# A change to a kernel

A Trainium2 kernel in raw Bass. Each change is traced through the code before it is run; then its result is given, and at the end why.

## The inputs

From the reference program:

~~~python
kernel_name = 'mk_gnn_preln_d2_gnn_r8_29ce80'
~~~

The reference program's inputs, by name, type and shape:

~~~text
x: float32 [12500, 32]
src: int32 [412500]
dst: int32 [412500]
edge_attr_2: float32 [412500, 2]
edge_type_16: int32 [412500]
edge_weight1: float32 [412500, 1]
L0_gnn_weight: float32 [4, 4, 32, 32]
L1_gnn_weight: float32 [8, 32, 32]
L1_gnn_w_comp: float32 [16, 8]
~~~

## The kernel

This version passes the check below. Parts that the changes do not touch are left out, as marked.

~~~python
from contextlib import ExitStack
import numpy as np
import concourse.bass as bass
from concourse import mybir
ALU = mybir.AluOpType
ACT = mybir.ActivationFunctionType
AX = mybir.AxisListType.X
F32 = mybir.dt.float32
I32 = mybir.dt.int32
BF16 = mybir.dt.bfloat16
P = 128
FEAT = 32
# ... lines 13 to 18 left out
TILES = -(-NODES // P)
LAST_ROWS = NODES - (TILES - 1) * P
GROUP = 7
GROUPS = TILES // GROUP
# ... lines 23 to 34 left out
STAGE_CHUNKS = 14
STAGE_COLS = EDGES // P // STAGE_CHUNKS
STAGED = P * STAGE_CHUNKS * STAGE_COLS
TAIL_COLS = (PADDED - STAGED) // P
TAIL_ROWS, TAIL_REST = divmod(EDGES - STAGED, TAIL_COLS)
assert TAIL_COLS * P + STAGED == PADDED and STAGE_CHUNKS == GROUPS
# ... lines 41 to 46 left out
NODE_ROWS = TILES * P
# ... lines 48 to 63 left out
def gnn_kernel(nc, x, src, dst, edge_attr, edge_type, edge_weight, w_basis, w_rel, w_comp, out):
    records = nc.dram_tensor("records", [PADDED + 1, REC], I32)
    h_table = nc.dram_tensor("h_table", [NODE_ROWS, FEAT], F32)
# ... lines 67 to 71 left out
    with ExitStack() as ctx:
# ... lines 73 to 92 left out
        prepare(nc, x, src, dst, edge_attr, edge_type, edge_weight, w_basis, w_rel, w_comp,
                records, sums, accs, x_sb, ident, w1_sb, w2_sb, node_id, last_edge, local_id,
                group_base, eps_sb, spare_row, ident_b, in_order, lower, fours, limits,
                h_table, placed)
        ordered_scatter_loop(nc, in_order, records, h_table, placed, starts, accs, ident, ident_b, w1_sb,
                             spare_row, fours, limits)
        any_order_loop(nc, 1, in_order, records, h_table, accs, ident, w1_sb, spare_row, lower)
# ... lines 100 to 149 left out
def table_rows(nc, act, ln, ps_t, ps_w, ht, rows_sb, eps_sb, table, j, h, first, more,
# ... lines 151 to 159 left out
    for k in range(GROUP):
# ... lines 161 to 167 left out
        act.dma_start(
            bass.AP(table, n * P * words, [[words, P], [1, words]]),
            rows_sb[:, k, 0:words]).then_inc(stored[k], 16)
def prepare(nc, x, src, dst, edge_attr, edge_type, edge_weight, w_basis, w_rel, w_comp,
            records, sums, accs, x_sb, ident, w1_sb, w2_sb, node_id, last_edge, local_id,
            group_base, eps_sb, spare_row, ident_b, in_order, lower, fours, limits,
                h_table, placed):
    with ExitStack() as ctx:
# ... lines 176 to 216 left out
        span_dst = sb("span_dst", [P, 2, GROUP, SPAN], I32)
        inside = sb("inside", [P, 2, GROUP])
        upto = sb("upto", [P, 1 + TILES])
        shift = sb("shift", [P, P])
        wrap = sb("wrap", [P, P])
        has = sb("has", [P, TILES])
        edge = sb("edge", [P, 2, TILES])
        quarter = sb("quarter", [P, 2, TILES])
        row = sb("row", [P, 2, TILES])
        spare = sb("spare", [P, 2, TILES])
        first_row = sb("first_row", [P, TILES], I32)
        h_all = sb("h_all", [P, TILES * FEAT])
        place_row = sb("place_row", [P, 2, GROUP], I32)
        place_h = sb("place_h", [P, 2, GROUP, FEAT])
        dst_all = sb("dst_all", [P, ORDER_COLS + 1], I32)
        falls = sb("falls", [P, ORDER_COLS])
        n_falls = sb("n_falls", [P, 1])
        ones = sb("ones", [P, P])
        ordered = sb("ordered", [P, 1])
        wr_sb = sb("wr_sb", [BASES, 2 * RELS, FEAT])
        wct = sb("wct", [BASES, RELS])
        wct_pad = sb("wct_pad", [BASES, 2, P])
        ps_spans, ps_a, ps_b = ps("ps_spans"), ps("ps_a"), ps("ps_b")
        x_pad, x_in, w_in = sem("x_pad"), sem("x_in"), sem("w_in")
        raw_in = [sem(f"raw_in{i}") for i in range(2)]
        rec_out = [sem(f"rec_out{i}") for i in range(2)]
        rec_zero, rec_made = sem("rec_zero"), sem("rec_made")
        tail_zero, tail_in, tail_made, tail_out = sem("tail_zero"), sem("tail_in"), sem("tail_made"), sem("tail_out")
        const_step, ident_ready = sem("const_step"), sem("ident_ready")
        ln_step, var_ready, std_ready, h_ready = sem("ln_step"), sem("var_ready"), sem("std_ready"), sem("h_ready")
        h_stored = sem("h_stored")
        zero_ready, acc_zeroed = sem("zero_ready"), sem("acc_zeroed")
        spans_marked, spans_counted = sem("spans_marked"), sem("spans_counted")
        wrel_ready, setup, search = sem("wrel_ready"), sem("setup"), sem("search")
        idx_ready, span_used = sem("idx_ready"), sem("span_used")
        span_got = [sem(f"span_got{i}") for i in range(2)]
        before_ready = sem("before_ready")
        pool_waited = sem("pool_waited")
        inside_step = sem("inside_step")
        counted = sem("counted")
        order_set, order_in, order_step, order_ready = sem("order_set"), sem("order_in"), sem("order_step"), sem("order_ready")
        h_kept, place_zeroed, place_ready = sem("h_kept"), sem("place_zeroed"), sem("place_ready")
        placed_out = [sem(f"placed_out{h}") for h in range(2)]
        raw = [(raw_dst, dst, 1), (raw_src, src, 1), (raw_type, edge_type, 1),
               (raw_attr, edge_attr, 2), (raw_norm, edge_weight, 1)]
        tail = [(t_dst, dst, 1), (t_src, src, 1), (t_type, edge_type, 1), (t_attr, edge_attr, 2),
                (t_norm, edge_weight, 1)]
        with nc.Block() as block:
            @block.sync
            def _(sp):
                sp.wait_ge(order_set, 1)
                sp.dma_start(dst_all[0:ORDER_PARTS - 1, :],
                             bass.AP(dst.tensor, 0, [[ORDER_COLS, ORDER_PARTS - 1], [1, ORDER_COLS + 1]])
                             ).then_inc(order_in, 16)
                sp.dma_start(dst_all[ORDER_PARTS - 1:ORDER_PARTS, 0:ORDER_COLS],
                             bass.AP(dst.tensor, (ORDER_PARTS - 1) * ORDER_COLS, [[ORDER_COLS, 1], [1, ORDER_COLS]])
                             ).then_inc(order_in, 16)
                whole = (TILES - 1) * P
                sp.wait_ge(x_pad, 1)
                sp.dma_start(x_sb[:, 0:(TILES - 1) * FEAT].rearrange("p (t f) -> p t f", f=FEAT),
                             x[0:whole, :].rearrange("(t p) f -> p t f", p=P)).then_inc(x_in, 16)
                sp.dma_start(x_sb[0:LAST_ROWS, (TILES - 1) * FEAT:], x[whole:NODES, :]).then_inc(x_in, 16)
                for v in range(GRID):
                    sp.dma_start(w1_sb[FEAT * v:FEAT * v + FEAT, :].rearrange("i (u o) -> i u o", o=FEAT),
                                 w_basis[:, v, :, :].rearrange("u i o -> i u o")).then_inc(w_in, 16)
                sp.dma_start(wr_sb[:], bass.AP(w_rel.tensor, 0, [[FEAT, BASES], [BASES * FEAT, 2 * RELS], [1, FEAT]])
                             ).then_inc(w_in, 16)
                with nc.allow_non_contiguous_dma("128 words"):
                    sp.dma_start(wct[:], w_comp.rearrange("r b -> b r")).then_inc(w_in, 16)
                def load(c, h):
                    for tile, array, width in raw:
                        n = width * STAGE_COLS
                        sp.dma_start(tile[:, h, :], bass.AP(array.tensor, c * n, [[n * STAGE_CHUNKS, P], [1, n]])
                                     ).then_inc(raw_in[h], 16)
                def store(c, h):
                    sp.wait_ge(rec_made, c + 1)
                    n = REC * STAGE_COLS
                    sp.dma_start(bass.AP(records, REC + c * n, [[n * STAGE_CHUNKS, P], [1, n]]),
                                 rec[:, h, :, :].rearrange("p e r -> p (e r)")).then_inc(rec_out[h], 16)
                load(0, 0)
                load(1, 1)
                with sp.Fori(0, STAGE_CHUNKS // 2 - 1) as i:
                    for h in range(2):
                        store(2 * i + h, h)
                        load(2 * i + h + 2, h)
                for h in range(2):
                    store(STAGE_CHUNKS - 2 + h, h)
                sp.wait_ge(h_kept, GROUPS)
                sp.dma_start(bass.AP(h_table, 0, [[FEAT, P], [P * FEAT, TILES], [1, FEAT]]),
                             h_all[:].rearrange("p (t f) -> p t f", f=FEAT)).then_inc(h_stored, 16)
                sp.wait_ge(tail_zero, 5)
                for tile, array, width in tail:
                    n = width * TAIL_COLS
                    sp.dma_start(tile[0:TAIL_ROWS, :], bass.AP(array.tensor, width * STAGED, [[n, TAIL_ROWS], [1, n]])
                                 ).then_inc(tail_in, 16)
                    sp.dma_start(tile[TAIL_ROWS:TAIL_ROWS + 1, 0:width * TAIL_REST],
                                 bass.AP(array.tensor, width * STAGED + TAIL_ROWS * n, [[n, 1], [1, width * TAIL_REST]])
                                 ).then_inc(tail_in, 16)
                sp.wait_ge(tail_made, 8)
                sp.dma_start(bass.AP(records, REC * (STAGED + 1), [[REC * TAIL_COLS, P], [1, REC * TAIL_COLS]]),
                             t_rec[:, :, :].rearrange("p e r -> p (e r)")).then_inc(tail_out, 16)
                sp.dma_start(bass.AP(records, 0, [[REC, 1], [1, REC]]), lead[:]).then_inc(tail_out, 16)
                sp.dma_start(bass.AP(sums, PADDED * FEAT, [[FEAT, 1], [1, FEAT]]), zeros[:]).then_inc(tail_out, 16)
                sp.wait_ge(tail_out, 48)
                sp.wait_ge(h_stored, 16)
                for h in range(2):
                    sp.wait_ge(rec_out[h], 16 * (STAGE_CHUNKS // 2))
            @block.gpsimd
            def _(pool):
                nc.gpsimd.memset(ident[:], 0.0).then_inc(const_step, 1)
                nc.gpsimd.memset(shift[:], 0.0).then_inc(const_step, 1)
                nc.gpsimd.memset(wrap[:], 0.0).then_inc(const_step, 1)
                nc.gpsimd.memset(fours[:], 0.0).then_inc(const_step, 1)
                nc.gpsimd.memset(lower[:], 1.0).then_inc(const_step, 1)
                pool.wait_ge(const_step, 5)
                for half in range(2):
                    nc.gpsimd.iota(fours[half * P // 2:(half + 1) * P // 2, half:half + 1].bitcast(I32),
                                   pattern=[[0, 1]], base=(127 + 64) << 23, channel_multiplier=-(2 << 23)
                                   ).then_inc(const_step, 1)
                    pool.wait_ge(const_step, 6 + half)
                nc.gpsimd.affine_select(out=ident[:], in_=ident[:], compare_op=ALU.not_equal, fill=1.0,
                                        base=0, pattern=[[-1, P]], channel_multiplier=1)
                nc.gpsimd.affine_select(out=shift[:], in_=shift[:], compare_op=ALU.not_equal, fill=1.0,
                                        base=1, pattern=[[-1, P]], channel_multiplier=1)
                nc.gpsimd.affine_select(out=wrap[:], in_=wrap[:], compare_op=ALU.not_equal, fill=1.0,
                                        base=1 - P, pattern=[[-1, P]], channel_multiplier=1)
                nc.gpsimd.iota(id_int[:], pattern=[[P, TILES]], base=0, channel_multiplier=1)
                nc.gpsimd.iota(column[:], pattern=[[1, P]], base=0, channel_multiplier=0)
                nc.gpsimd.iota(tile_base[:], pattern=[[P, TILES]], base=0, channel_multiplier=0)
                nc.gpsimd.iota(local_int[:], pattern=[[1, GROUP * P]], base=0, channel_multiplier=0)
                nc.gpsimd.iota(spare_int[:], pattern=[[0, 1]], base=NODE_ROWS, channel_multiplier=1)
                nc.gpsimd.affine_select(out=lower[:], in_=lower[:], compare_op=ALU.is_gt, fill=0.0,
                                        base=0, pattern=[[-1, P]], channel_multiplier=1)
                nc.gpsimd.iota(base_int[:], pattern=[[-GROUP * P, GROUPS]], base=0,
                               channel_multiplier=0).then_inc(ident_ready, 1)
                nc.gpsimd.memset(rec[:].rearrange("p a e r -> p (a e r)"), 0).then_inc(rec_zero, 1)
                spans = dst.rearrange("(s e) -> s e", e=SPAN)
                def fetch(i, h, first):
                    pool.wait_ge(idx_ready, 2 * i + h + 1)
                    if not first:
                        pool.wait_ge(span_used, 2 * i + h - 1)
                    pool.sem_inc(pool_waited, 1)
                    for k in range(GROUP):
                        pool.indirect_dma_start(
                            out=span_dst[:, h, k, :], out_offset=None, in_=spans,
                            in_offset=bass.IndirectOffsetOnAxis(ap=span_idx[:, h, k:k + 1], axis=0)
                        ).then_inc(span_got[h], 16)
                def place(i, h):
                    pool.wait_ge(place_ready, 2 * i + h + 1)
                    pool.sem_inc(pool_waited, 1)
                    for k in range(GROUP):
                        pool.indirect_dma_start(
                            out=placed.ap(), out_offset=bass.IndirectOffsetOnAxis(ap=place_row[:, h, k:k + 1], axis=0),
                            in_=place_h[:, h, k, :], in_offset=None).then_inc(placed_out[h], 16)
                fetch(0, 0, True)
                fetch(0, 1, True)
                with pool.Fori(1, GROUPS // 2) as i:
                    for h in range(2):
                        fetch(i, h, False)
                nc.gpsimd.memset(t_dst[:], NODES).then_inc(tail_zero, 1)
                for tile in (t_src, t_type, t_attr, t_norm):
                    nc.gpsimd.memset(tile[:], 0).then_inc(tail_zero, 1)
                nc.gpsimd.memset(t_rec[:].rearrange("p e r -> p (e r)"), 0).then_inc(tail_made, 1)
                nc.gpsimd.memset(lead[:], -1).then_inc(tail_made, 1)
                nc.gpsimd.memset(zeros[:], 0.0).then_inc(tail_made, 1)
                pool.wait_ge(tail_made, 3)
                pool.wait_ge(tail_in, 160)
                nc.gpsimd.tensor_copy(t_rec[:, :, R_DST], t_dst[:]).then_inc(tail_made, 1)
                nc.gpsimd.tensor_copy(t_rec[:, :, R_SRC], t_src[:]).then_inc(tail_made, 1)
                nc.gpsimd.tensor_copy(t_rec[:, :, R_TYPE], t_type[:]).then_inc(tail_made, 1)
                nc.gpsimd.tensor_copy(t_rec[:].bitcast(F32)[:, :, R_ATTR:R_ATTR + 2],
                                      t_attr[:].rearrange("p (e a) -> p e a", a=2)).then_inc(tail_made, 1)
                nc.gpsimd.tensor_copy(t_rec[:].bitcast(F32)[:, :, R_NORM], t_norm[:]).then_inc(tail_made, 1)
                pool.wait_ge(place_zeroed, 16 * ZERO_STORES)
                with pool.Fori(0, GROUPS // 2) as i:
                    for h in range(2):
                        place(i, h)
                for h in range(2):
                    pool.wait_ge(placed_out[h], 16 * GROUP * (GROUPS // 2))
            @block.vector
            def _(dve):
                nc.vector.memset(x_sb[:, (TILES - 1) * FEAT:], 0.0).then_inc(x_pad, 1)
                nc.vector.memset(ones[:], 1.0)
                nc.vector.memset(ones_b[:], 1.0)
                nc.vector.memset(dst_all[:, ORDER_COLS:], NODES).then_inc(order_set, 1)
                nc.vector.memset(eps_sb[:], EPS).then_inc(setup, 1)
                nc.vector.memset(upto[:, 0:1], 0.0).then_inc(setup, 1)
                nc.vector.memset(wct_pad[:].rearrange("b a c -> b (a c)"), 0.0).then_inc(setup, 1)
                nc.vector.memset(zero_rows[:], 0.0).then_inc(zero_ready, 1)
                dve.wait_ge(setup, 3)
                dve.wait_ge(ident_ready, 1)
                nc.vector.tensor_copy(node_id[:], id_int[:]).then_inc(setup, 1)
                nc.vector.tensor_copy(local_id[:], local_int[:]).then_inc(setup, 1)
                nc.vector.tensor_copy(spare_row[:], spare_int[:])
                nc.vector.tensor_copy(ident_b[:], ident[:])
                nc.vector.tensor_scalar(limits[:], fours[:], 2.0, None, ALU.mult)
                nc.vector.tensor_copy(group_base[:], base_int[:]).then_inc(setup, 1)
                dve.wait_ge(order_in, 32)
                firsts = dst_all[0:ORDER_PARTS, 0:ORDER_COLS].rearrange("p (s e) -> p s e", e=SPAN)[:, :, 0]
                nc.vector.tensor_scalar(first_lo[0:ORDER_PARTS, :], firsts, P - 1, None, ALU.bitwise_and)
                nc.vector.tensor_scalar(first_hi[0:ORDER_PARTS, :], firsts, -P, None, ALU.bitwise_and
                                        ).then_inc(spans_marked, 1)
                dve.wait_ge(spans_marked, 1)
                wide = [ORDER_PARTS, PART_SPANS, P]
                nc.vector.tensor_tensor(not_past[0:ORDER_PARTS, :, :], first_lo[0:ORDER_PARTS, :].unsqueeze(2).to_broadcast(wide),
                                        column[0:ORDER_PARTS, :].unsqueeze(1).to_broadcast(wide), ALU.is_le)
                wide = [ORDER_PARTS, PART_SPANS, TILES]
                hi = first_hi[0:ORDER_PARTS, :].unsqueeze(2).to_broadcast(wide)
                bases = tile_base[0:ORDER_PARTS, :].unsqueeze(1).to_broadcast(wide)
                nc.vector.tensor_tensor(in_tile[0:ORDER_PARTS, :, :], hi, bases, ALU.is_equal)
                nc.vector.tensor_tensor(in_lower[0:ORDER_PARTS, :, :], hi, bases, ALU.is_lt).then_inc(spans_marked, 1)
                nc.vector.tensor_tensor(falls[0:ORDER_PARTS, :], dst_all[0:ORDER_PARTS, 1:],
                                        dst_all[0:ORDER_PARTS, 0:ORDER_COLS], ALU.is_lt).then_inc(order_step, 1)
                dve.wait_ge(order_step, 1)
                nc.vector.tensor_reduce(n_falls[0:ORDER_PARTS, :], falls[0:ORDER_PARTS, :], AX, ALU.add
                                        ).then_inc(order_step, 1)
                dve.wait_ge(spans_counted, 1)
                nc.vector.tensor_scalar(span_no[:], ps_spans[:, 0:TILES], -1.0, 0.0, ALU.add, ALU.max).then_inc(search, 1)
                dve.wait_ge(search, 1)
                nc.vector.tensor_scalar(span_base[:], span_no[:], float(SPAN), None, ALU.mult).then_inc(search, 1)
                def indices(i, h):
                    nodes = bass.ds((2 * i + h) * GROUP, GROUP)
                    nc.vector.tensor_copy(ids[:, h, :], node_id[:, nodes])
                    nc.vector.tensor_copy(span_idx[:, h, :], span_no[:, nodes]).then_inc(idx_ready, 1)
                indices(0, 0)
                indices(0, 1)
                dve.wait_ge(w_in, 96)
                for par in range(2):
                    last = nc.vector.tensor_copy(
                        wct_pad[:, par, :].rearrange("b (g q r) -> b g q r", g=4, q=2)[:, :, par, :],
                        wct[:].unsqueeze(1).to_broadcast([BASES, 4, RELS]))
                last.then_inc(setup, 1)
                dve.wait_ge(x_in, 32)
                def normalise(j, h, first):
                    if not first:
                        dve.wait_ge(h_kept, j - 1)
                    ln_group(nc, dve, ln, x_sb[:, bass.ds(j * GCOLS, GCOLS)], j, h, ln_step,
                             var_ready, std_ready, h_ready)
                dve.wait_ge(wrel_ready, 1)
                nc.vector.tensor_copy(w2_sb[:], ps_a[:]).then_inc(setup, 1)
                dve.wait_ge(setup, 8)
                dve.wait_ge(rec_zero, 1)
                def make(i, h, first):
                    dve.wait_ge(raw_in[h], 80 * i + 80)
                    if not first:
                        dve.wait_ge(rec_out[h], 16 * i)
                    r = rec[:, h, :, :]
                    rf = r.bitcast(F32)
                    nc.vector.tensor_copy(r[:, :, R_DST], raw_dst[:, h, :])
                    nc.vector.tensor_copy(r[:, :, R_SRC], raw_src[:, h, :])
                    nc.vector.tensor_copy(r[:, :, R_TYPE], raw_type[:, h, :])
                    nc.vector.tensor_copy(rf[:, :, R_ATTR:R_ATTR + 2],
                                          raw_attr[:, h, :].rearrange("p (e a) -> p e a", a=2))
# ... lines 470 to 476 stand in the diff
                    for k in range(GROUP):
                        last = nc.vector.tensor_scalar(
                            hits[:], span_dst[:, h, k, :], ids[:, h, k:k + 1], 0.0, ALU.is_le, ALU.add,
                            accum_out=inside[:, h, k:k + 1])
                        if k < GROUP - 1:
                            last.then_inc(inside_step, 1)
                            dve.wait_ge(inside_step, j * (GROUP - 1) + k + 1)
                    last.then_inc(span_used, 1)
                    dve.wait_ge(span_used, j + 1)
                    nc.vector.tensor_tensor(upto[:, bass.ds(1 + j * GROUP, GROUP)], inside[:, h, :],
                                            span_base[:, bass.ds(j * GROUP, GROUP)], ALU.add).then_inc(counted, 1)
                with dve.Fori(1, GROUPS // 2) as i:
                    for h in range(2):
                        count_inside(i - 1, h)
# ... lines 491 to 497 stand in the diff
                dve.wait_ge(before_ready, 1)
                dve.wait_ge(order_ready, 1)
                nc.vector.tensor_scalar(ordered[:], ps_a[:, 0:1], 0.0, None, ALU.is_equal)
                nc.vector.tensor_scalar(in_order[:], ps_a[0:1, 0:1], 0.0, None, ALU.is_equal)
                nc.vector.memset(limits[0:P // 2, 1:2], 2.0 ** 120)
                nc.vector.tensor_tensor(has[:], upto[:, 1:], ps_b[:, 0:TILES], ALU.is_gt)
                nc.vector.tensor_copy(edge[:, 0, :], ps_b[:, 0:TILES])
                nc.vector.memset(spare[:, 1, :], float(PADDED))
                nc.vector.tensor_scalar(spare[:, 0, :], node_id[:], float(PADDED), None, ALU.add)
                nc.vector.tensor_scalar(edge[:, 1, :], upto[:, 1:], -1.0, None, ALU.add).then_inc(counted, 1)
                dve.wait_ge(counted, GROUPS + 1)
                nc.vector.tensor_scalar(quarter[:], edge[:], float(QEDGES), None, ALU.is_ge)
                nc.vector.scalar_tensor_tensor(out=row[:], in0=edge[:], scalar=float(QUARTERS), in1=spare[:],
                                               op0=ALU.mult, op1=ALU.subtract).then_inc(counted, 1)
                for q in range(2, QUARTERS):
                    dve.wait_ge(counted, GROUPS + q)
                    nc.vector.scalar_tensor_tensor(out=quarter[:], in0=edge[:], scalar=float(q * QEDGES), in1=quarter[:],
                                                   op0=ALU.is_ge, op1=ALU.add).then_inc(counted, 1)
                dve.wait_ge(counted, GROUPS + QUARTERS)
                nc.vector.scalar_tensor_tensor(out=row[:], in0=quarter[:], scalar=-float(QUARTERS * QEDGES - 1),
                                               in1=row[:], op0=ALU.mult, op1=ALU.add).then_inc(counted, 1)
                dve.wait_ge(counted, GROUPS + QUARTERS + 1)
                nc.vector.scalar_tensor_tensor(out=row[:], in0=row[:], scalar=ordered[:, 0:1],
                                               in1=has[:].unsqueeze(1).to_broadcast([P, 2, TILES]),
                                               op0=ALU.mult, op1=ALU.mult).then_inc(counted, 1)
                dve.wait_ge(counted, GROUPS + QUARTERS + 2)
                nc.vector.tensor_tensor(first_row[:], row[:, 0, :], spare[:, 0, :], ALU.add)
                nc.vector.tensor_tensor(last_edge[:], row[:, 1, :], spare[:, 1, :], ALU.add).then_inc(counted, 1)
                dve.wait_ge(counted, GROUPS + QUARTERS + 3)
                dve.wait_ge(h_kept, GROUPS)
                def fill(i, h, first):
                    j = 2 * i + h
                    if not first:
                        dve.wait_ge(placed_out[h], 16 * GROUP * i)
                    nc.vector.tensor_copy(place_row[:, h, :], first_row[:, bass.ds(j * GROUP, GROUP)])
                    nc.vector.tensor_copy(place_h[:, h, :, :].rearrange("p t f -> p (t f)"),
# ... lines 534 to 542 stand in the diff
                act.wait_ge(x_in, 32)
                act.wait_ge(order_in, 32)
                act.wait_ge(setup, 1)
                def zero_rows_of(z):
                    act.dma_start(bass.AP(placed, z * (P * ZERO_WORDS), [[ZERO_WORDS, P], [1, ZERO_WORDS]]), zero_rows[:]
                                  ).then_inc(place_zeroed, 16)
                def keep_h(j, h):
                    act.wait_ge(h_ready, j + 1)
                    nc.scalar.copy(h_all[:, bass.ds(j * GCOLS, GCOLS)], ln["h"][:, h, :]).then_inc(h_kept, 1)
                with act.Fori(0, GROUPS // 2) as i:
                    for h in range(2):
                        j = 2 * i + h
                        root(nc, act, ln, eps_sb, j, h, var_ready, std_ready)
                        keep_h(j, h)
                        for n in range(GROUP_STORES):
                            zero_rows_of(j * GROUP_STORES + n)
                for z in range(GROUPS * GROUP_STORES, ZERO_STORES):
                    zero_rows_of(z)
                for acc in accs:
                    for n in range(ACC_PARTS):
                        act.dma_start(bass.AP(acc, n * PART_WORDS, [[ACC_WORDS, P], [1, PART_WORDS]]),
                                      zero_rows[:, 0:PART_WORDS]).then_inc(acc_zeroed, 16)
                act.wait_ge(acc_zeroed, 16 * COPIES * ACC_PARTS)
            @block.tensor
            def _(pe):
                pe.wait_ge(ident_ready, 1)
                pe.wait_ge(spans_marked, 2)
                for r in range(PART_SPANS):
                    nc.tensor.matmul(ps_spans[:, 0:TILES], not_past[0:ORDER_PARTS, r, :], in_tile[0:ORDER_PARTS, r, :],
                                     start=(r == 0), stop=False)
                    mm = nc.tensor.matmul(ps_spans[:, 0:TILES], ones_b[0:ORDER_PARTS, :], in_lower[0:ORDER_PARTS, r, :],
                                          start=False, stop=(r == PART_SPANS - 1))
                mm.then_inc(spans_counted, 1)
                pe.wait_ge(setup, 7)
                pe.wait_ge(w_in, 96)
                wr = wr_sb[:].rearrange("b (r q) o -> b q r o", q=2)
                nc.tensor.matmul(ps_a[:], wct_pad[:, 0, :], wr[:, 0, :, :], start=True, stop=False)
                nc.tensor.matmul(ps_a[:], wct_pad[:, 1, :], wr[:, 1, :, :], start=False, stop=True
                                 ).then_inc(wrel_ready, 1)
                pe.wait_ge(setup, 8)
                pe.wait_ge(order_step, 2)
                nc.tensor.matmul(ps_a[:, 0:1], ones[0:ORDER_PARTS, :], n_falls[0:ORDER_PARTS, :], start=True, stop=True
                                 ).then_inc(order_ready, 1)
                pe.wait_ge(counted, GROUPS)
                nc.tensor.matmul(ps_b[:, 0:TILES], shift[:], upto[:, 1:], start=True, stop=False)
                nc.tensor.matmul(ps_b[:, 0:TILES], wrap[:], upto[:, 0:TILES], start=False, stop=True
                                 ).then_inc(before_ready, 1)
        nc.clear_and_free_semaphores(sems)
        nc.all_engine_barrier()
def group_first(group):
    group(0, 0, True)
    group(1, 1, True)
def from_block(t, n):
    return not isinstance(t, int) or t >= n
def ordered_scatter_loop(nc, in_order, records, h_table, placed, starts, accs, ident, ident_b, w1_sb, spare_row,
                         fours, limits):
    groups = TILES_PER_BLOCK // COPY_SET
    ROW = FEAT + 2
    with ExitStack() as ctx:
        def sb(name, shape, dt=F32):
            return ctx.enter_context(nc.sbuf_tensor(f"{name}_s", shape, dt))
        def ps(name):
            return ctx.enter_context(nc.psum_tensor(f"{name}_s", [P, BLOCK], F32))
        def sem(name):
            return ctx.enter_context(nc.semaphore(f"{name}_s"))
        rec = sb("rec", [P, 2, QUARTERS, PER_PART + 1, REC], I32)
        h_in = sb("h_in", [P, 2, PER_PART, QUARTERS * FEAT])
        goes_on = sb("goes_on", [P, 2, PER_PART, QUARTERS * FEAT], BF16)
        keep = sb("keep", [P, 2, BLOCK])
        running = sb("running", [P, 2, BLOCK])
        start_col = sb("start_col", [P, 1])
        start_int = sb("start_int", [QUARTERS, 1], I32)
        start_row = sb("start_row", [QUARTERS, FEAT])
        source = sb("source", [P, 2, TILES_PER_BLOCK])
        part_of = sb("part_of", [P, 2, TILES_PER_BLOCK], I32)
        source_b = sb("source_b", [P, 2, 2, TILES_PER_BLOCK], BF16)
        scaled = sb("scaled", [P, TILES_PER_BLOCK, 2])
        centre_int = sb("centre_int", [P, GRID], I32)
        centre = sb("centre", [P, GRID])
# ... lines 622 to 647 left out
        def each_block(eng, work):
# ... lines 649 to 651 left out
            with eng.Fori(2, BLOCKS // 2 - 1) as i:
# ... lines 653 to 658 left out
        with nc.Block() as block:
            @block.sync
            def _(sp):
                with sp.If(sp.value_load(in_order[0:1, 0:1]) > 0):
                    def load(t, h):
                        sp.dma_start(
                            rec[:, h, :, :, :].rearrange("p q e r -> p q (e r)"),
                            bass.AP(records, t * (BLOCK * REC),
                                    [[PER_PART * REC, P], [QEDGES * REC, QUARTERS], [1, (PER_PART + 1) * REC]])
                        ).then_inc(rec_in[h], 16)
                        words = TILES_PER_BLOCK * FEAT
                        sp.dma_start(h_in[:, h, :, :].rearrange("p e c -> p (e c)"),
                                     bass.AP(placed, t * (P * words), [[words, P], [1, words]])).then_inc(placed_in[h], 16)
                    def reload(i, h):
                        t = 2 * i + h
                        if has_next(t, 2):
                            sp.wait_ge(prepared, t + 1)
                            sp.wait_ge(placed_turned, t + 1)
                            load(t + 2, h)
                    load(0, 0)
                    load(1, 1)
                    each_block(sp, reload)
            @block.gpsimd
            def _(pool):
                with pool.If(pool.value_load(in_order[0:1, 0:1]) > 0):
                    nc.gpsimd.iota(centre_int[:], pattern=[[1, GRID]], base=0, channel_multiplier=0).then_inc(setup, 1)
                    with nc.allow_non_contiguous_dma("four words"):
                        pool.dma_start(start_int[:], bass.AP(records, REC + R_DST, [[QEDGES * REC, QUARTERS], [1, 1]])
                                       ).then_inc(start_in, 16)
                    pool.wait_ge(start_in, 16)
                    pool.indirect_dma_start(out=start_row[:], out_offset=None, in_=h_table.ap(),
# ... lines 690 to 694 left out
                    with nc.allow_non_contiguous_dma("128 words"):
                        pool.dma_start(start_col[:], bass.AP(starts, 0, [[1, P], [1, 1]])).then_inc(start_in, 16)
# ... lines 697 to 976 left out
def ordered_edge_loop(nc, in_order, records, table, sums, ident, ident_b):
    with ExitStack() as ctx:
# ... lines 979 to 1003 left out
        with nc.Block() as block:
            @block.sync
            def _(sp):
                with sp.If(sp.value_load(in_order[0:1, 0:1]) > 0):
                    def load(t, h):
                        sp.dma_start(
                            rec[:, h, :, :, :].rearrange("p q e r -> p q (e r)"),
                            bass.AP(records, t * (BLOCK * REC),
                                    [[PER_PART * REC, P], [QEDGES * REC, QUARTERS], [1, (PER_PART + 1) * REC]])
                        ).then_inc(rec_in[h], 16)
                    def store(t, h):
                        sp.wait_ge(sum_ready, t + 1)
                        words = TILES_PER_BLOCK * FEAT
                        sp.dma_start(bass.AP(sums, t * (P * words), [[words, P], [1, words]]), turned_sb[:, h, :]
                                     ).then_inc(stored[h], 16)
                    load(0, 0)
                    load(1, 1)
                    with sp.Fori(0, BLOCKS // 2 - 1) as i:
                        for h in range(2):
                            t = 2 * i + h
                            sp.wait_ge(weighed_ready, t + 1)
                            load(t + 2, h)
                            store(t, h)
                    for h in range(2):
                        store(BLOCKS - 2 + h, h)
# ... lines 1029 to 1031 left out
            def _(pool):
                with pool.If(pool.value_load(in_order[0:1, 0:1]) > 0):
# ... lines 1034 to 1046 left out
                    with pool.Fori(1, BLOCKS // 2) as i:
# ... lines 1048 to 1050 left out
            def _(dve):
                with dve.If(dve.value_load(in_order[0:1, 0:1]) > 0):
# ... lines 1053 to 1097 left out
                    with dve.Fori(1, BLOCKS // 2 - 1) as i:
# ... lines 1099 to 1106 left out
            def _(pe):
                with pe.If(pe.value_load(in_order[0:1, 0:1]) > 0):
# ... lines 1109 to 1135 left out
                    with pe.Fori(1, BLOCKS // 2) as i:
# ... lines 1137 to 1139 left out
            def _(act):
                with act.If(act.value_load(in_order[0:1, 0:1]) > 0):
# ... lines 1142 to 1153 left out
                    with act.Fori(1, BLOCKS // 2) as i:
                        for h in range(2):
                            copies(i, h, False)
def any_order_loop(nc, layer, in_order, records, table, accs, ident, w1_sb, spare_row, lower):
    groups = TILES_PER_BLOCK // COPY_SET
    with ExitStack() as ctx:
# ... lines 1160 to 1198 left out
        with nc.Block() as block:
            @block.sync
            def _(sp):
                with sp.If(sp.value_load(in_order[0:1, 0:1]) == 0):
                    def load(t, h):
                        sp.dma_start(
                            rec[:, h, :, :, :].rearrange("p q e r -> p q (e r)"),
                            bass.AP(records, t * (BLOCK * REC) + REC,
                                    [[PER_PART * REC, P], [QEDGES * REC, QUARTERS], [1, PER_PART * REC]])
                        ).then_inc(rec_in[h], 16)
                    load(0, 0)
                    load(1, 1)
                    with sp.Fori(0, BLOCKS // 2 - 1) as i:
                        for h in range(2):
                            sp.wait_ge(prepared, 2 * i + h + 1)
                            load(2 * i + h + 2, h)
            @block.gpsimd
            def _(pool):
                with pool.If(pool.value_load(in_order[0:1, 0:1]) == 0):
# ... lines 1218 to 1250 left out
                    with pool.Fori(1, BLOCKS // 2 - 1) as i:
# ... lines 1252 to 1259 left out
            def _(dve):
                with dve.If(dve.value_load(in_order[0:1, 0:1]) == 0):
# ... lines 1262 to 1374 left out
                    with dve.Fori(1, BLOCKS // 2 - 1) as i:
# ... lines 1376 to 1381 left out
            def _(pe):
                with pe.If(pe.value_load(in_order[0:1, 0:1]) == 0):
# ... lines 1384 to 1446 left out
                    with pe.Fori(1, BLOCKS // 2) as i:
# ... lines 1448 to 1450 left out
            def _(act):
                with act.If(act.value_load(in_order[0:1, 0:1]) == 0):
# ... lines 1453 to 1469 left out
                    with act.Fori(1, BLOCKS // 2) as i:
                        for h in range(2):
                            copies(i, h, False)
def update_nodes(nc, accs, table2, x_sb, ident, w2_sb, eps_sb):
    with ExitStack() as ctx:
# ... lines 1475 to 1492 left out
        with nc.Block() as block:
            @block.sync
            def _(sp):
                def load(i, h, first):
                    j = 2 * i + h
                    if not first:
                        sp.wait_ge(totalled, j - 1)
                    for n, acc in enumerate(accs):
                        sp.dma_start(parts[:, h, n, :].rearrange("p (t f) -> p t f", f=FEAT),
                                     bass.AP(acc, j * (GROUP * P * FEAT), [[FEAT, P], [P * FEAT, GROUP], [1, FEAT]])
                                     ).then_inc(parts_in[h], 16)
                load(0, 0, True)
                load(0, 1, True)
                with sp.Fori(1, GROUPS // 2) as i:
                    for h in range(2):
                        load(i, h, False)
            @block.vector
            def _(dve):
# ... lines 1511 to 1524 left out
                with dve.Fori(1, GROUPS // 2) as i:
# ... lines 1526 to 1528 left out
            def _(pe):
# ... lines 1530 to 1533 left out
                with pe.Fori(1, GROUPS // 2) as i:
# ... lines 1535 to 1537 left out
            def _(act):
# ... lines 1539 to 1543 left out
                with act.Fori(1, GROUPS // 2 - 1) as i:
# ... lines 1545 to 1550 left out
def ordered_finish(nc, in_order, records, sums, x_sb, last_edge, local_id, group_base, carry_id,
                   out):
    with ExitStack() as ctx:
# ... lines 1554 to 1575 left out
        with nc.Block() as block:
            @block.sync
            def _(sp):
                with sp.If(sp.value_load(in_order[0:1, 0:1]) > 0):
                    sp.dma_start(ends_dst[:].rearrange("k a r -> k (a r)"),
                                 bass.AP(records, QEDGES * REC, [[QEDGES * REC, K], [1, 2 * REC]])).then_inc(ends_in, 16)
                    sp.dma_start(ends_sum[:], bass.AP(sums, QUARTERS * (QEDGES - 1) * FEAT, [[FEAT, K], [1, FEAT]])
                                 ).then_inc(ends_in, 16)
                    def store(i, h, tiles):
                        j = 2 * i + h
                        sp.wait_ge(x_ready, j + 1)
                        sp.dma_start(
                            bass.AP(out.tensor, j * (GROUP * P * FEAT), [[FEAT, P], [P * FEAT, tiles], [1, FEAT]]),
                            new_x[:, h, 0:tiles * FEAT].rearrange("p (t f) -> p t f", f=FEAT)
                        ).then_inc(out_stored[h], 16)
                    with sp.Fori(0, GROUPS // 2 - 1) as i:
                        for h in range(2):
                            store(i, h, GROUP)
                    store(GROUPS // 2 - 1, 0, GROUP)
                    store(GROUPS // 2 - 1, 1, GROUP - 1)
# ... lines 1596 to 1600 left out
            def _(pool):
                with pool.If(pool.value_load(in_order[0:1, 0:1]) > 0):
# ... lines 1603 to 1615 left out
                    with pool.Fori(1, GROUPS // 2) as i:
# ... lines 1617 to 1619 left out
            def _(dve):
                with dve.If(dve.value_load(in_order[0:1, 0:1]) > 0):
# ... lines 1622 to 1662 left out
                    with dve.Fori(1, GROUPS // 2 - 1) as i:
# ... lines 1664 to 1670 left out
            def _(pe):
                with pe.If(pe.value_load(in_order[0:1, 0:1]) > 0):
# ... lines 1673 to 1683 left out
                    with pe.Fori(1, GROUPS // 2) as i:
                        for h in range(2):
                            carry(2 * i + h, h, False)
def any_order_finish(nc, in_order, accs, x, x_sb, out):
    with ExitStack() as ctx:
# ... lines 1689 to 1698 left out
        with nc.Block() as block:
            @block.sync
            def _(sp):
                with sp.If(sp.value_load(in_order[0:1, 0:1]) == 0):
# ... lines 1703 to 1705 left out
                    def load(i, h, first):
                        j = 2 * i + h
                        if not first:
                            sp.wait_ge(totalled, j - 1)
                        for n, acc in enumerate(accs):
                            sp.dma_start(parts[:, h, n, :].rearrange("p (t f) -> p t f", f=FEAT),
                                         bass.AP(acc, j * (GROUP * P * FEAT), [[FEAT, P], [P * FEAT, GROUP], [1, FEAT]])
                                         ).then_inc(parts_in[h], 16)
                    load(0, 0, True)
                    load(0, 1, True)
                    with sp.Fori(1, GROUPS // 2) as i:
                        for h in range(2):
                            load(i, h, False)
# ... lines 1719 to 1724 left out
            def _(dve):
                with dve.If(dve.value_load(in_order[0:1, 0:1]) == 0):
# ... lines 1727 to 1737 left out
                    with dve.Fori(0, GROUPS // 2) as i:
# ... lines 1739 to 1755 left out
~~~

## The check

Each version is built for the chip and then run in the instruction-level simulator with its race detector on. The run must end, and the outputs must be finite and agree with the reference within bounds. A version can fail by a data race, a semaphore race, a deadlock, NaN or inf, wrong values, a read of memory that it has not written, or a refusal by the build. The simulator fills memory that was never written with NaN and refuses most reads of bytes that still belong to an earlier tile. The race detector takes semaphore waits and drains, with what follows from them, as order. Queue order serves between TensorE's matmuls and transposes, except in the row-tile case below; on another engine it does not order a compute instruction's write after an earlier compute instruction's read, whatever the distance. It also counts as data races, when nothing orders them, two engines on one PSUM bank and 32-partition quadrant, reads included; two matmuls from different row tiles of one tiling mode into one bank and quadrant; and two Pool instructions in which different Q7 cores both read or both write the same 16 partitions, the cores being counted from each operand's start partition. A wait on an engine's compute instruction covers its earlier compute instructions. Most reads of SBUF or PSUM bytes last written under another tensor's name are refused, padding included.

## Change 1, to the kernel above

~~~diff
--- before.py
+++ after.py
@@ -470,7 +470,6 @@
                     nc.vector.tensor_copy(rf[:, :, R_NORM], raw_norm[:, h, :]).then_inc(rec_made, 1)
                 for h in range(2):
                     normalise(h, h, True)
-                    make(0, h, True)
                 def count_inside(i, h):
                     j = 2 * i + h
                     dve.wait_ge(span_got[h], 16 * GROUP * (i + 1))
@@ -491,7 +490,6 @@
                         dve.wait_ge(counted, 2 * i + h - 1)
                         indices(i, h)
                         normalise(2 * i + h, h, False)
-                        make(i, h, False)
                 for h in range(2):
                     count_inside(GROUPS // 2 - 1, h)
                 dve.wait_ge(counted, GROUPS)
@@ -534,9 +532,12 @@
                                           h_all[:, bass.ds(j * GCOLS, GCOLS)]).then_inc(place_ready, 1)
                 fill(0, 0, True)
                 fill(0, 1, True)
+                for h in range(2):
+                    make(0, h, True)
                 with dve.Fori(1, GROUPS // 2) as i:
                     for h in range(2):
                         fill(i, h, False)
+                        make(i, h, False)
             @block.scalar
             def _(act):
                 act.wait_ge(zero_ready, 1)
~~~

### Trace

1. The diff, hunk by hunk.
- Hunk 1 removes `make(0, h, True)` after `normalise(h, h, True)` on VectorE. It touches `rec`, the five `raw_*` tiles, `raw_in[h]` and `rec_made`.
- Hunk 2 removes `make(i, h, False)` from the `count_inside` loop. It touches the same buffers and also `rec_out[h]`.
- Hunk 3 puts both `make(0, h, True)` calls after the two first `fill` calls, and `make(i, h, False)` after `fill(i, h, False)` in the fill loop.

2. Counts. `GROUPS = STAGE_CHUNKS = 14`, so both VectorE loops are `Fori(1, 7)`, with i = 1..6. `make` still runs 2 + 12 = 14 times, and `rec_made` reaches 14. The last `store(13, 1)` waits for 14. `raw_in[h]` ends at 7 × 80 = 560, and make(6, h) waits for 80·6 + 80 = 560. The counts agree.

3. Removed waits. The waits on `raw_in[h]` and `rec_out[h]` move with `make`. `dve.wait_ge(rec_zero, 1)` stays early and still precedes the first write of `rec`. `normalise` and `indices` do not read `raw_*` or `rec`. The body of `ln_group` is left out.

4. The new dependency. The sync queue now blocks at `sp.wait_ge(rec_made, 1)` in store(0, 0) until VectorE gets past `fill(0, 1, True)`. What stands behind that point on the sync queue?
- The `h_table` store, on `h_stored`. Only the sync queue waits for it.
- `sp.wait_ge(tail_zero, 5)` and the ten tail loads, which bring `tail_in` to 160.
- The tail stores.
The tail loads come after all 14 stores, so `tail_in` ≥ 160 needs `rec_made` ≥ 14, that is make(6, 1).

5. Can VectorE reach the first makes without the sync queue advancing? Its earlier waits are:
- `order_in`, `x_in` and `w_in`, all issued by the sync queue before `load(0, 0)`.
- `span_got[h]`, from the Pool `fetch`, which needs only `idx_ready` and `span_used` from VectorE.
- `h_kept`, from ScalarE, which needs `h_ready`.
- `before_ready` and `order_ready`, from TensorE.
None of these lies behind store(0, 0). Both first fills skip the `placed_out` wait, so `place_ready` reaches 2. make(0, 0) and make(0, 1) wait for `raw_in[h]` ≥ 80, which `load(0, 0)` and `load(1, 1)` give. `rec_made` reaches 2.

6. Sync queue, trips by hand.
- i = 0, h = 0: store(0, 0) passes at `rec_made` 1, then load(2, 0).
- i = 0, h = 1: store(1, 1) passes at 2, then load(3, 1).
- i = 1, h = 0: store(2, 0) waits for `rec_made` ≥ 3, which needs make(1, 0).

7. VectorE, trip i = 1, h = 0. `fill(1, 0, False)` now comes before make(1, 0) and opens with `dve.wait_ge(placed_out[0], 16 * GROUP * 1)`, a value of 112. Only the seven indirect DMAs of Pool's `place(0, 0)` increment `placed_out[0]` that far. Can Pool issue them?

8. Pool order. After the fetch loop come the tail memsets, `pool.wait_ge(tail_made, 3)`, and `pool.wait_ge(tail_in, 160)`. Next come the five copies into `t_rec`, `pool.wait_ge(place_zeroed, ...)`, and only then the `place` loop. `place(0, 0)` therefore stands behind `tail_in` ≥ 160. By step 4 that needs the sync queue to pass all 14 stores, and by step 6 it is held at the third.

9. The chain closes:
- VectorE waits for `placed_out[0]` ≥ 112, and the value is 0.
- Pool waits for `tail_in` ≥ 160, and the value is 0.
- The sync queue waits for `rec_made` ≥ 3, and the value is 2.
- The third `rec_made` increment is on VectorE, behind its blocked wait.
No other printed line increments `tail_in`, `rec_made` or `placed_out`. Middle trips and the last trip (i = 6) are never reached. In the original all 14 makes ended before any `fill`, so `tail_in` was free to complete.

10. Is there a race before the stall?
- load(2, 0) overwrites `raw_*[:, 0, :]` after `sp.wait_ge(rec_made, 1)`. That increment sits on the last copy of make(0, 0), and a wait on an engine's compute instruction covers its earlier compute instructions.
- `raw_in[0]` could hold increments from load(0, 0) and load(2, 0) together, but load(2, 0) is issued only after make(0, 0) passed its wait at 80.
- The new neighbours are the `fill` copies, into `place_row` and `place_h`. The `make` copies write `rec` and read `raw_*`, which are disjoint from those.
- `rec` is zeroed by Pool under its own name, ordered by `rec_zero`.
- No operand, shape, PSUM bank or allocation changes, so the build has nothing new to refuse.

11. Weighing. The accesses made before the stall are ordered by `rec_made`, `raw_in` and `rec_zero`. The cycle VectorE → Pool → sync queue → VectorE follows from program order on three queues and holds on every schedule, at fill trip i = 1, h = 0. The run is expected to stop there in a deadlock.

Verdict before the run: it deadlocks (chance of passing: 2 in 100).

### Result

The version deadlocked.

~~~text
DeadlockException: Deadlock detected!
simulate(): machine quiescent with 10 timeline(s) still parked — deadlock:
  Core 0: SP waits for DVE, DVE waits for PL, PL waits for SP.
  The program has branches, so an instruction said to be still to come may never run.
  Core 0: SP is stuck at I-8965 (FusedRegOps, just before kernel.py:294): rec_made (Sem108) is 2 and must be >= 3. DVE I-743 (TensorCopy, kernel.py:470) would add 1, but comes 10 instructions after I-8986, where DVE is stuck; 1 more instruction would add to it.
  Core 0: DVE is stuck at I-8986 (FusedRegOps, just before kernel.py:530): placed_out0 (Sem142) is 0 and must be >= 112. PL I-323 (DMACopy, kernel.py:368) would add 16, but comes 10 instructions after I-304, where PL is stuck; 6 more instructions would add to it.
  Core 0: PL is stuck at I-304 (TensorCopy, kernel.py:384): tail_in (Sem110) is 0 and must be >= 160. SP I-138 (DMACopy, kernel.py:310) would add 16, but comes 23 instructions after I-8965, where SP is stuck; 9 more instructions would add to it.
  Core 0: ACT is stuck at I-1040 (EventSemaphore, just after kernel.py:564): barrier_Pool
~~~

## Trying a fix

Steps 7 to 9 found this cycle: `placed_out0` is 0 of 112, `tail_in` 0 of 160, `rec_made` 2 of 3. The repair must free `place` from the tail loads, so Pool's `place` loop goes ahead of `pool.wait_ge(tail_in, 160)`; every `make` stays after the counting.

~~~diff
--- before.py
+++ after.py
@@ -381,4 +381,8 @@
                 nc.gpsimd.memset(zeros[:], 0.0).then_inc(tail_made, 1)
                 pool.wait_ge(tail_made, 3)
+                pool.wait_ge(place_zeroed, 16 * ZERO_STORES)
+                with pool.Fori(0, GROUPS // 2) as i:
+                    for h in range(2):
+                        place(i, h)
                 pool.wait_ge(tail_in, 160)
                 nc.gpsimd.tensor_copy(t_rec[:, :, R_DST], t_dst[:]).then_inc(tail_made, 1)
@@ -388,8 +392,4 @@
                                       t_attr[:].rearrange("p (e a) -> p e a", a=2)).then_inc(tail_made, 1)
                 nc.gpsimd.tensor_copy(t_rec[:].bitcast(F32)[:, :, R_NORM], t_norm[:]).then_inc(tail_made, 1)
-                pool.wait_ge(place_zeroed, 16 * ZERO_STORES)
-                with pool.Fori(0, GROUPS // 2) as i:
-                    for h in range(2):
-                        place(i, h)
                 for h in range(2):
                     pool.wait_ge(placed_out[h], 16 * GROUP * (GROUPS // 2))
~~~

Each `place` now needs only `place_ready` from a `fill` and the zero stores of ScalarE, neither of which waits for the sync queue's tail. The later fills and makes can then bring `rec_made` to 14, after which the tail loads release Pool's copies. All counts stay, and the tail tiles are separate from `place_row` and `place_h`. The remaining risk is a race on a left-out line that the stall hid; it looks small. Chance of passing: 92 in 100.

The patched version passed the check.

The run confirms that the cycle is gone and that the new order passes, on the simulator alone, as the patched version was not run on a chip. The patch cures the fault. "needs only `place_ready`" is too narrow: `pool.wait_ge(tail_made, 3)` and the `fetch` loop also precede `place`. It gives up issuing Pool's five tail copies before the places. The tail loads could instead go ahead of the stores.

## Why change 1 failed

The rule is that a wait holds back everything after it on its queue, so a producer must not stand behind a wait that can be met only through its own increment. It comes from program order on the queues. In the original kernel all 14 `make` calls came before the first `fill`, so the stores did not depend on `place`.

A chip would hang too (not run): the Trainium skill, in "Debugging Trainium Hangs", lists an unsatisfiable set of semaphore waits as a cause of hangs.

The trace in hindsight. Step 9 decided it, by closing the cycle that steps 4, 6, 7 and 8 had laid out; these steps hold. Steps 3 and 5 rested in part on the left-out bodies of `ln_group` and `root`; the result settles that doubt for progress, since VectorE reached the wait in `fill` at trip i = 1. The list of earlier waits in step 5 is not complete: VectorE also waits for `ident_ready` and `rec_zero` from Pool, for `spans_counted` and `wrel_ready` from TensorE, and for its own semaphores such as `setup` and `counted`. None of these lies behind store(0, 0) either, so the conclusion of the step stands. The run also reached the deadlock with no race reported, as step 10 expected, and the patched version then ran to its end with none.

To carry over. When a change moves a producer such as `make` behind a new wait on its engine, follow that wait through the program order of the other queues, and check that nothing needed to meet it stands behind a wait for an increment that comes only after the new wait.
